# A change to a kernel

A Trainium2 kernel in Tile. Each change is traced through the code before it is run; then its result is given, and at the end why.

## The inputs

From the reference program:

~~~python
kernel_name = 'mk_adaln_d1_jaxref_r4_bd4b18'
~~~

The reference program's inputs, by name, type and shape:

~~~text
L0_attn_x: float32 [8, 1024, 256]
L0_attn_A: float32 [256, 256]
L0_attn_B: float32 [256, 256]
L0_attn_C: float32 [256, 256]
L0_attn_gamma: float32 [256]
L0_attn_beta: float32 [256]
L0_ffn_wf: float32 [256, 256]
L0_ffn_uf: float32 [256, 256]
L0_ffn_bf: float32 [256]
L0_ffn_wi: float32 [256, 256]
L0_ffn_ui: float32 [256, 256]
L0_ffn_bi: float32 [256]
L0_ffn_wc: float32 [256, 256]
L0_ffn_uc: float32 [256, 256]
L0_ffn_bc: float32 [256]
L0_ffn_wo: float32 [256, 256]
L0_ffn_uo: float32 [256, 256]
L0_ffn_bo: float32 [256]
L0_ffn_in_c: float32 [256]
L0_c: float32 [8, 256]
L0_wmod: float32 [256, 1536]
~~~

## The kernel

This version passes the check below. Parts that the changes do not touch are left out, as marked.

~~~python
from collections import deque
from contextlib import ExitStack
import concourse.bass as bass
import concourse.tile as tile
from concourse import mybir
from concourse.masks import make_identity
from concourse._compat import with_exitstack
F32 = mybir.dt.float32
I32 = mybir.dt.int32
AF = mybir.ActivationFunctionType
ALU = mybir.AluOpType
AX = mybir.AxisListType
PSUM = bass.MemoryType.PSUM
DRAM = bass.MemoryType.DRAM
P = 128
NB = 8
S = 1024
D = 256
KC = D // P
J = 16
L = S // J
WARM = 52
UNIT = 8
GROUP = 16
NGROUP = L // GROUP
TOL = 2.0 ** -20
EPS = 1e-5
IDLE = 3
FLOOR = 0.25
W32 = 32
Q = P // W32
@with_exitstack
def adaln_kernel(
    ctx: ExitStack,
    tc: tile.TileContext,
    x: bass.AP,
# ... lines 37 to 50 left out
    wo: bass.AP,
    uo: bass.AP,
    bo: bass.AP,
    in_c: bass.AP,
    c: bass.AP,
    wmod: bass.AP,
    out: bass.AP,
):
    nc = tc.nc
    ctx.enter_context(tc.manual_schedule())
    const = ctx.enter_context(tc.tile_pool(name="const", bufs=1))
    big = ctx.enter_context(tc.tile_pool(name="big", bufs=1))
    ld = ctx.enter_context(tc.tile_pool(name="ld", bufs=6))
    late = ctx.enter_context(tc.tile_pool(name="late", bufs=1))
    gates_p = ctx.enter_context(tc.tile_pool(name="gates_p", bufs=5))
    cpool = ctx.enter_context(tc.tile_pool(name="cpool", bufs=2))
    small = ctx.enter_context(tc.tile_pool(name="small", bufs=3))
    dram = ctx.enter_context(tc.tile_pool(name="dram", bufs=1, space=DRAM))
    psum = ctx.enter_context(tc.tile_pool(name="psum", bufs=1, space=PSUM))
    rings = {"rec": deque(["r0", "r1"]), "mm": deque(["m0", "m1", "m2"]), "gate": deque(["y0", "y1", "y2"])}
    def shaped(t, shape):
        n = 1
        for v in shape[1:]:
            n *= v
        t = t[: shape[0], :n]
        return t.rearrange("p (a b) -> p a b", a=shape[1]) if len(shape) == 3 else t
    def bank_at(place, shape, name):
        return shaped(psum.tile([P, 512], F32, tag=place, name=name), shape)
    def bank(shape, name, tag="mm"):
        ring = rings[tag]
        ring.rotate(-1)
        return bank_at(ring[-1], shape, name)
    def rec_bank(wide=False):
        return bank([P, KC, NB * J], "rec", "mm" if wide else "rec")
    def load_tile(name):
        return ld.tile([P, 2, D], F32, tag="ld", name=name)
    T = big.tile([P, KC, NB, L * J], F32, name="T")
    H = big.tile([P, KC, NB, L * J], F32, name="H")
    E = big.tile([P, KC, NB, J + 1], F32, name="E")
    def at_step(s):
        return slice(s * J, (s + 1) * J)
    idle = gates_p.tile([P, 2, D], F32, tag="gate", name="idle")
    nc.vector.memset(idle[:, 0, :], 0.0)
    idle_ps = bank([P, D], "idle_ps", "rec")
    def idle_mm():
        nc.tensor.matmul(idle_ps, idle[:, 0, :P], idle[:, 0, :], start=True, stop=True)
    for _ in range(IDLE):
        idle_mm()
    ident = const.tile([P, P], F32, name="ident")
    make_identity(nc, ident)
    mhalf = const.tile([P, 4], F32, name="mhalf")
    nc.gpsimd.memset(mhalf, -0.5)
    ones = const.tile([P, 1], F32, name="ones")
    nc.gpsimd.memset(ones, 1.0)
    nc.gpsimd.memset(E, 0.0)
    wT = {n: const.tile([P, KC, D], F32, name=f"{n}T") for n in
          ("A", "B", "C", "wf", "uf", "wi", "ui", "wc", "uc", "wo", "uo")}
    bias = {n: const.tile([P, KC], F32, name=f"{n}_col") for n in ("bf", "bi", "bc", "in_c")}
    first = {n: const.tile([P, KC], F32, name=f"{n}_first") for n in ("bf", "bi", "bc")}
    bo_bc = const.tile([P, D], F32, name="bo_bc")
    mods = const.tile([P, 4, NB], F32, name="mods")
    spare = const.tile([P, 6, 4, D], F32, name="spare")
    scT = const.tile([P, KC, NB], F32, name="scT")
    scR = const.tile([P, KC, P], F32, name="scR")
    rows = dram.tile([NB, 3, D], F32, name="rows")
    h1_rows = dram.tile([NB, S, D], F32, name="h1_rows")
    h2_rows = dram.tile([NGROUP * NB, Q, P, 2 * D // Q], F32, name="h2_rows")
    def unit_rows(t, b, u):
        rows = t[b].rearrange("(j s) d -> j s d", j=J)[:, u * UNIT : (u + 1) * UNIT]
        return rows if u >= 2 * (NGROUP - 1) else rows.rearrange("j s d -> s j d")
    def by_step(t):
        return t.rearrange("b (j s) d -> (b j) s d", j=J)
    def x_place(u):
        spots = {2: (0, 2), 3: (0, 3), 4: (1, 3)}
        if u == 0:
            return [gates_p.tile([P, 2, D], F32, tag="gate", name="x0") for _ in range(4)]
        if u == 1:
            return [cpool.tile([P, 2, D], F32, tag="c", name="x1") for _ in range(2)]
        if u in spots:
            k, pair = spots[u]
            t = H[:, k, :, pair * 2 * P : (pair + 1) * 2 * P]
        else:
            return [spare[:, 2 * (u - 5) + i] for i in range(2)]
        return [t[:, :4, :], t[:, 4:, :]]
    flat = spare[:, :3].rearrange("p u r d -> p (u r d)").rearrange("p (n m) -> p n m", m=P)
    sums = {n: flat[:, 4 * i : 4 * i + 4, :] for i, n in enumerate(("wi", "ui", "wc", "uc", "wf", "uf"))}
    h_sums = [spare[:, 3, 2 * i : 2 * i + 2, :].rearrange("p r (b m) -> p (r b) m", b=2) for i in range(2)]
    c_sums = spare[:, 4, 0:2, :].rearrange("p r (b m) -> p (r b) m", b=2)
    gb_rows = [spare[:, 4, 2 + i, :] for i in range(2)]
    ga_rows = [spare[:, 5, 2 * i : 2 * i + 2, :] for i in range(2)]
    def load_mod(col, queue):
        w = load_tile(f"wm_{col}")
        queue.dma_start(w, wmod[:, col * D : (col + 1) * D].rearrange("(k p) j -> p k j", p=P))
        return w
    def load_weight(src, name, queue):
        w = load_tile(f"{name}_nat")
        queue.dma_start(w, src.rearrange("(o p) i -> p o i", p=P))
        return w
    def silu_c():
        pair = load_tile("c_sb")
        c_sb, sig = pair[:NB, 0, :], pair[:NB, 1, :]
        nc.scalar.dma_start(c_sb, c)
        return c_sb, sig
    def silu_t(c_sb, sig):
        nc.scalar.activation(sig, c_sb, AF.Sigmoid)
        nc.vector.tensor_tensor(sig, c_sb, sig, ALU.mult)
        ps = bank([P, KC, NB], "scT_ps")
        for k in range(KC):
            nc.tensor.transpose(ps[:, k, :], sig[:, k * P : (k + 1) * P], ident[:NB, :NB])
        idle_mm()
        nc.vector.tensor_copy(
            scR.rearrange("p k (b j) -> p k b j", b=NB),
            ps.unsqueeze(3).to_broadcast([P, KC, NB, J]),
        )
        nc.scalar.copy(scT, ps)
    def mod_rows(w, i):
        ps = bank([P, D], f"row_ps_{i}", "gate")
        for k in range(KC):
            nc.tensor.matmul(ps, scR[:, k, :], w[:, k, :], start=(k == 0), stop=(k == KC - 1))
        if i == 0:
            nc.scalar.copy(row_mod[:, 0, :], ps)
        else:
            nc.scalar.add(row_mod[:, 1, :], ps, 1.0)
    def mod_cols(w, i, j0):
        ps = bank([P, 2, NB], f"mod_ps_{i}", "gate")
        for o in range(KC):
# ... lines 177 to 181 left out
            if o == KC - 1:
# ... lines 183 to 185 left out
                else:
                    nc.scalar.add(dst, ps, 1.0)
            yield 4
    def gate_rows(wa, wb, gm):
        ps = bank([NB, 2, D], "gate_ps", "rec")
        for g, w in enumerate((wa, wb)):
            for k in range(KC):
                nc.tensor.matmul(
                    ps[:, g, :], scT[:, k, :], w[:, k, :], start=(k == 0), stop=(k == KC - 1)
                )
        sgn, mag = load_tile("sgn")[:NB, :, :], load_tile("mag")[:NB, :, :]
        nc.vector.tensor_scalar(sgn, ps, 0.0, 2.0, ALU.is_ge, ALU.mult)
        nc.vector.tensor_scalar(sgn, sgn, -1.0, None, ALU.add)
# ... lines 199 to 207 left out
    def weight_sums(name):
        w, z = wT[name], sums[name]
        a11, a21, a12, a22 = (w[:, k, m * P : (m + 1) * P] for k in range(KC) for m in range(2))
        for dst, a, b, op in ((z[:, 0, :], a21, a22, ALU.add), (z[:, 1, :], z[:, 0, :], a11, ALU.subtract),
                              (z[:, 2, :], a11, a21, ALU.subtract), (z[:, 3, :], a12, z[:, 1, :], ALU.subtract)):
            nc.gpsimd.tensor_tensor(dst, a, b, op)
    def token_sums(engine, dst, v):
        engine.tensor_tensor(
            dst[:, 0:2, :], v[:, :, P:], v[:, 0, :].rearrange("p (n c) -> p n c", n=2), ALU.subtract
        )
        engine.tensor_tensor(dst[:, 2, :], v[:, 1, P:], dst[:, 0, :], ALU.subtract)
        engine.tensor_tensor(dst[:, 3, :], v[:, 1, :P], dst[:, 2, :], ALU.subtract)
    def transposed(name, w, tag, copy=None):
        ps = bank([P, KC, D], f"{name}_ps", tag)
        for k in range(KC):
            for o in range(KC):
                nc.tensor.transpose(
                    ps[:, k, o * P : (o + 1) * P], w[:, o, k * P : (k + 1) * P], ident
                )
            if k == KC - 1:
                (copy or nc.scalar.copy)(wT[name], ps)
            yield 2
    def whole(parts):
        for _ in parts:
            pass
# ... lines 233 to 247 left out
    def stats(dst, src, tag):
        st = small.tile([P, 6], F32, tag=f"st{tag}", name=f"st{tag}")
        nc.vector.bn_stats(st, src)
        nc.vector.bn_aggr(dst, st)
    def rstd_of(mv, n, tag):
        v = small.tile([P, n], F32, tag=f"v{tag}", name=f"v{tag}")
        nc.vector.tensor_scalar(v, mv[:, :, 1], EPS, None, ALU.add)
        r = small.tile([P, n], F32, tag=f"r{tag}", name=f"r{tag}", bufs=6)
        nc.gpsimd.tensor_tensor(r, v, mhalf[:, :n], ALU.pow)
        return r
    class FirstNorm:
        def __init__(self, keep=False):
            self.keep, self.tiles, self.ends, self.known, self.tp = keep, [], {}, {}, {}
        def load(self, s0, t):
            n = t.shape[1]
            nc.sync.dma_start(t, by_step(x)[:, s0 : s0 + n, :])
            self.tiles += [(s0 + q, t[:, q, :]) for q in range(n)]
            if self.keep:
                self.ends[s0 + n - 1] = (s0, t)
        def load_unit(self, u, parts=None):
            for i, t in enumerate(x_place(u)):
                if parts is None or i in parts:
                    self.load(u * UNIT + i * t.shape[1], t)
        def measure(self, i):
            if i >= len(self.tiles):
                return
            n = 2 if i < UNIT else 4
            if i % n == 0:
                self.mv = small.tile([P, 4, 2], F32, tag="mv1", name="mv1", bufs=6)[:, :n, :]
            stats(self.mv[:, i % n, :], self.tiles[i][1], "1")
            if i % n == n - 1:
                r = rstd_of(self.mv, n, "1")
                for q in range(n):
                    self.known[i - i % n + q] = (self.mv[:, q, 0:1], r[:, q : q + 1])
        def shift(self, i):
            if i >= len(self.tiles):
                return
            row, (m, r) = self.tiles[i][1], self.known.pop(i)
            nc.vector.scalar_tensor_tensor(
                row, row, m, row_mod[:, 1, :], ALU.subtract, ALU.mult
            )
            nc.vector.scalar_tensor_tensor(row, row, r, row_mod[:, 0, :], ALU.mult, ALU.add)
            if self.tiles[i][0] in self.ends:
                s0, t = self.ends[self.tiles[i][0]]
                nc.sync.dma_start(by_step(h1_rows)[:, s0 : s0 + t.shape[1], :], t)
        def turn(self, i):
            if i >= len(self.tiles):
                return
            tp = self.tp[i] = bank([P, KC, P], "tp1", "gate")
            for k in range(KC):
                nc.tensor.transpose(
                    tp[:, k, :], self.tiles[i][1][:, k * P : (k + 1) * P], ident
                )
        def place(self, i):
            if i in self.tp:
                nc.scalar.copy(T[:, :, :, at_step(self.tiles[i][0])], split(self.tp.pop(i)))
    def seed_b(s, wide=False):
        ps = rec_bank(wide)
        for k in range(KC):
            for m in range(KC):
                nc.tensor.matmul(
                    ps[:, m, :], wT["B"][:, k, m * P : (m + 1) * P], T[:, k, :, at_step(s)],
                    start=(k == 0 and m == 0), stop=False, skip_group_check=True,
                )
        return ps
    def seed_h(s):
        ps = rec_bank()
        nc.scalar.copy(split(ps), H[:, :, :, at_step(s)])
        return ps
    def split(ps):
        return ps.rearrange("p k (b j) -> p k b j", b=NB)
    def keep_b(ps, s):
        nc.scalar.copy(H[:, :, :, at_step(s)], split(ps))
    def add_a(ps, src):
        for k in range(KC):
            for m in range(KC):
                nc.tensor.matmul(
                    ps[:, m, :], wT["A"][:, k, m * P : (m + 1) * P], src[:, k, :, :],
                    start=False, stop=(k == KC - 1), skip_group_check=True,
                )
    starts, ends = E[:, :, :, 0:J], E[:, :, :, 1 : J + 1]
    class Sweep:
        def __init__(self, keep, direct=0):
            self.keep, self.direct, self.src, self.ps = keep, direct, starts, {}
            self.single = False
        def seed(self, s):
            if s < L and s not in self.ps:
                self.ps[s] = seed_b(s) if s < self.direct else seed_h(s)
        def step(self, s):
            ps = self.ps.pop(s)
            add_a(ps, self.src)
            if not self.single:
                self.seed(s + 1)
            if self.keep:
                dst = H[:, :, :, at_step(s)]
            elif s == L - 1:
                dst = ends
            else:
                dst = split(load_tile("h")[:, :, : NB * J])
            nc.scalar.activation(dst, split(ps), AF.Tanh)
            if self.single:
                self.seed(s + 1)
            self.src = dst
        def one_bank(self):
            self.single = True
            ring = rings["rec"]
            return ring.popleft()
    class Behind:
        def __init__(self):
            self.xt, self.py, self.r3, self.po, self.o = {}, {}, {}, {}, {}
            self.ct, self.ut, self.h1, self.turned, self.mv = {}, {}, {}, {}, {}
            self.act, self.half, self.gb, self.ga = {}, {}, {}, {}
            self.banks, self.late_act, self.y = {}, {}, {}
        def take_banks(self, other=None):
            self.other = other
            free = ["m0", "m1", "m2", other if other is not None else rings["rec"][-1]]
            self.banks = dict(zip(("py", "x2", "x1", "po"), free))
        def hand_back(self):
            return self.other
        def at(self, i):
            g, b = divmod(i, NB)
            return g, b, slice(g * 2 * P, (g + 1) * 2 * P)
        def load(self, i, halves=(0, 1), pool=None):
            g, b, _ = self.at(i)
            for name, to, src in (("xt", self.xt, x), ("h1", self.h1, h1_rows)):
                if i not in to:
                    if pool is None:
                        to[i] = load_tile(name)
                    else:
                        to[i] = pool.tile([P, 2, D], F32, tag="gate", name=name)
                for q in halves:
                    nc.sync.dma_start(to[i][:, q, :], unit_rows(src, b, 2 * g + q))
        def load_ga(self, i, place=None):
            g, b, _ = self.at(i)
            self.ga[i] = ga_rows[i % 2] if place is None else place
            nc.sync.dma_start(
                self.ga[i].rearrange("p a d -> p (a d)"),
                rows[b, 0:2, :].rearrange("a d -> (a d)").partition_broadcast(P),
            )
        def load_gb(self, i):
            g, b, _ = self.at(i)
            self.gb[i] = gb_rows[i % 2]
            nc.sync.dma_start(self.gb[i], rows[b, 2, :].partition_broadcast(P))
        def add_beta(self, i):
            g, b, _ = self.at(i)
            nc.gpsimd.tensor_tensor(
                self.xt[i], self.xt[i],
                self.ga[i][:, 1, :].unsqueeze(1).to_broadcast([P, 2, D]), ALU.add,
            )
        def reorder(self, i):
            g, b, cols = self.at(i)
            if g < NGROUP - 1:
                return
            for k in range(KC):
                nc.gpsimd.tensor_copy(
                    T[:, k, b, cols].rearrange("p (q j s) -> p q j s", q=2, j=J),
                    H[:, k, b, cols].rearrange("p (q s j) -> p q j s", q=2, j=J),
                )
        def project_seed(self, i):
            self.py[i, (0, 1)] = py = bank_at(self.banks["py"], [P, 2, D], "py")
            nc.scalar.copy(py, self.h1[i])
        def project(self, i, halves=(0, 1)):
            g, b, _ = self.at(i)
            h = T if g == NGROUP - 1 else H
            shape = [P, len(halves), D]
            seeded = (i, halves) in self.py
            if not seeded:
                self.py[i, halves] = (
                    bank_at(self.banks["py"], shape, "py") if self.banks else bank(shape, "py")
                )
            py = self.py[i, halves]
            for n, q in enumerate(halves):
                cq = slice((2 * g + q) * P, (2 * g + q + 1) * P)
                for k in range(KC):
                    nc.tensor.matmul(
                        py[:, n, :], h[:, k, b, cq], wT["C"][:, k, :],
                        start=(not seeded and n == 0 and k == 0), stop=(k == KC - 1),
                        skip_group_check=True,
                    )
                yield
            if not seeded:
                h1 = self.h1[i]
                nc.vector.tensor_tensor(
                    py, py, h1[:, halves[0] : halves[0] + len(halves), :], ALU.add
                )
        def norm_b(self, i, halves=(0, 1)):
            py, n = self.py.pop((i, halves)), len(halves)
            g, b, cols = self.at(i)
            mv = small.tile([P, 2, 2], F32, tag="mv2", name="mv2")[:, :n, :]
            for m in range(n):
                stats(mv[:, m, :], py[:, m, :], "2")
            self.half[i] = rstd_of(mv, n, "2")
            yield
            for m, q in enumerate(halves):
                nc.vector.scalar_tensor_tensor(
                    T[:, q, b, cols], py[:, m, :], mv[:, m, 0:1], self.ga[i][:, 0, :],
                    ALU.subtract, ALU.mult,
                )
        def norm_c(self, i, halves=(0, 1)):
            g, b, cols = self.at(i)
            n, xt, r = len(halves), self.xt[i], self.half.pop(i)
            places = [xt[:, q, :] if halves == (0,) else H[:, q, b, cols] for q in halves]
            for m, q in enumerate(halves):
                nc.vector.scalar_tensor_tensor(
                    places[m], T[:, q, b, cols], r[:, m : m + 1], xt[:, q, :], ALU.mult, ALU.add
                )
            yield
            mv3 = self.mv[i] = small.tile([P, 2, 2], F32, tag="mv3", name="mv3")[:, :n, :]
            for m, row in enumerate(places):
                stats(mv3[:, m, :], row, "3")
            self.half[i] = rstd_of(mv3, n, "3")
        def norm_d(self, i, halves=(0, 1)):
            n, mv3, r3 = len(halves), self.mv.pop(i), self.half.pop(i)
            nmr = small.tile([P, 2], F32, tag="nmr", name="nmr", bufs=6)[:, :n]
            nc.vector.scalar_tensor_tensor(nmr, mv3[:, :, 0], -1.0, r3, ALU.mult, ALU.mult)
            for m, q in enumerate(halves):
                self.r3[i, q] = (nmr[:, m : m + 1], r3[:, m : m + 1])
        def norms(self, i, halves=(0, 1)):
            whole(self.norm_b(i, halves))
            whole(self.norm_c(i, halves))
            self.norm_d(i, halves)
        def second_rows(self, i):
            g, b, cols = self.at(i)
            row = gates_p.tile([P, 2 * D], F32, tag="gate", name="row")
            for q in range(2):
                nmr, r3 = self.r3.pop((i, q))
                nc.scalar.activation(
                    row.rearrange("p (a q k f) -> p q k a f", a=Q, q=2, k=KC)[:, q],
                    H[:, q, b, cols].rearrange("p (k a f) -> p k a f", k=KC, a=Q),
                    AF.Identity, bias=nmr, scale=r3,
                )
            nc.sync.dma_start(
                h2_rows[i].rearrange("a p e -> p a e"), row.rearrange("p (a e) -> p a e", a=Q)
            )
        def near_rows(self, i):
            g, b, cols = self.at(i)
            for q in range(2):
                nmr, r3 = self.r3.pop((i, q))
                nc.scalar.activation(
                    T[:, q, b, cols], H[:, q, b, cols], AF.Identity, bias=nmr, scale=r3
                )
        def near(self, i):
            g, b, cols = self.at(i)
            tp = bank([P, KC, 2 * P], "tp2")
            for q in range(2):
                for k in range(KC):
                    nc.tensor.transpose(
                        tp[:, k, q * P : (q + 1) * P],
                        T[:, q, b, g * 2 * P + k * P : g * 2 * P + (k + 1) * P], ident,
                    )
            self.turned[i] = tp
            for k in range(KC):
                self.second(i, k)
        def second_back(self, i):
            g, b, cols = self.at(i)
            nc.sync.dma_start(
                T[:, :, b, cols],
                h2_rows[i].rearrange("a (m t) e -> (a m) (t e)", t=Q)
                .rearrange("p (c e) -> p c e", c=KC),
            )
        def second_turn(self, i, k):
            g, b, cols = self.at(i)
            if k == 0:
                self.turned[i] = gates_p.tile([P, KC, 2 * P], F32, tag="gate", name="turned")
            pieces = T[:, :, b, cols].rearrange("p c (t q k f) -> p k c t q f", t=2, q=2, k=KC)
            nc.vector.transpose(
                self.turned[i][:, k, :].rearrange("p (q m c t) -> p c t q m", q=2, m=W32, c=2),
                pieces[:, k],
            )
        def second(self, i, k):
            g, b, cols = self.at(i)
            nc.scalar.activation(
                T[:, k, b, cols], self.turned[i][:, k, :], AF.Identity,
                bias=mods[:, k, b : b + 1], scale=mods[:, 2 + k, b : b + 1],
            )
        def h_sum(self, i):
            g, b, cols = self.at(i)
            token_sums(nc.gpsimd, h_sums[i % 2], T[:, :, b, cols])
        names = (("wi", "ui", "bi", AF.Sigmoid), ("wc", "uc", "bc", AF.Tanh),
                 ("wf", "uf", "bf", AF.Sigmoid))
        def results(self, i):
            if i not in self.y:
                a, b, c = (bank_at(f"y{n}", [P, 2, 2 * P], f"y{n}") for n in range(3))
                self.y[i] = [(a[:, 0, :], b[:, 0, :]), (a[:, 1, :], b[:, 1, :]), (c[:, 0, :], c[:, 1, :])]
                self.whole_y = a, b, c
            return self.y[i]
        def gates_x(self, i, which):
            g, b, cols = self.at(i)
            y = self.results(i)
            for m in range(KC):
                for q in which:
                    for k in range(KC):
                        nc.tensor.matmul(
                            y[q][m], wT[self.names[q][0]][:, k, m * P : (m + 1) * P],
                            T[:, k, b, cols], start=(q == 0 or q == 2 and m == 0) and k == 0,
                            stop=(k == KC - 1), skip_group_check=True,
                        )
        M1, M2, M3, M4, M5, M6, M7 = (0, 0), (2, 2), (7, 3), (3, 7), (4, 4), (5, 6), (6, 5)
        def operand(self, i, state):
            g, b, cols = self.at(i)
            v = self.ct[g] if state else T[:, :, b, cols]
            z = c_sums if state else h_sums[i % 2]
            return [v[:, k, n * P : (n + 1) * P] for k in range(KC) for n in range(2)] + [
                z[:, n, :] for n in range(4)
            ]
        def product(self, i, n, state, which, dst, fresh=False):
            name = self.names[n][1 if state else 0]
            w, z = wT[name], sums[name]
            blocks = [w[:, k, m * P : (m + 1) * P] for k in range(KC) for m in range(2)] + [
                z[:, m, :] for m in range(4)
            ]
            nc.tensor.matmul(
                dst, blocks[which[0]], self.operand(i, state)[which[1]],
                start=fresh, stop=True, skip_group_check=True,
            )
        def gates(self, i):
# ... lines 564 to 571 left out
            ya, yb, yc = (t.rearrange("p n (r c) -> p n r c", r=2) for t in self.whole_y)
            def put(gates, state, which, place):
                for n in gates:
                    if place < 2:
                        dst = x_of[n][:, place, :]
                        self.product(i, n, state, which, dst, fresh=n // 2 not in begun)
                        begun.add(n // 2)
                    else:
                        m, half = divmod(place - 2, 2)
                        dst = y[n][m][:, half * P : (half + 1) * P]
                        self.product(i, n, state, which, dst)
            def both(gates, which, place):
                for state in parts:
                    put(gates, state, which, place)
            late_act = self.late_act[i] = gates_p.tile([P, KC, 2 * P], F32, tag="gate", name="act")
            kept = late_act.rearrange("p k (n c) -> p (k n) c", n=2)
            def views(gates, m, half):
                if len(gates) == 2:
                    return x2, (ya, yb)[m][:, :, half, :], kept[:, 0:2, :]
                return x1, yc[:, m : m + 1, half, :], kept[:, 2:3, :]
            def copy(gates, m):
                xs, block, twice = views(gates, m, 0)
                nc.scalar.copy(block, xs[:, :, 0, :])
                if m == 0:
                    nc.scalar.copy(twice, xs[:, :, 1, :])
            def add(gates, m):
                xs, block, twice = views(gates, m, 1)
                nc.vector.tensor_tensor(block, xs[:, :, 0, :], twice, ALU.add)
            for state in parts:
                for which, place in ((self.M1, 0), (self.M5, 1)):
                    for gates in (duo_, one):
                        put(gates, state, which, place)
            copy(duo_, 0)
            copy(one, 0)
# ... lines 606 to 609 left out
            yield "sums"
            add(duo_, 0)
            yield "sums"
            add(one, 0)
            both(duo_, self.M7, 0)
            both(one, self.M7, 0)
# ... lines 616 to 619 left out
            yield "last sums"
            add(duo_, 1)
            add(one, 1)
            yield "last"
            both(duo_, self.M4, 4)
            both(one, self.M3, 3)
            both(one, self.M4, 4)
        def gate_acts(self, i):
# ... lines 628 to 630 left out
            for n in range(3):
                if n == 2 and i in self.late_act:
                    act.append(self.late_act.pop(i))
                else:
                    act.append(gates_p.tile([P, KC, 2 * P], F32, tag="gate", name="act"))
# ... lines 636 to 643 left out
        def state(self, i):
            g, b, cols = self.at(i)
            ai, ag, af = self.act.pop(i)
            if b == 0:
                ct = self.ct[g] = cpool.tile([P, KC, 2 * P], F32, tag="c", name="ct")
                for m in range(KC):
                    nc.vector.scalar_tensor_tensor(
                        ct[:, m, :], af[:, m, :], bias["in_c"][:, m : m + 1], ai[:, m, :],
                        ALU.mult, ALU.add,
                    )
            else:
                ct = self.ct[g]
                nc.vector.tensor_tensor(af, af, ct, ALU.mult)
                nc.vector.tensor_tensor(ct, af, ai, ALU.add)
            if b < NB - 1:
                token_sums(nc.vector, c_sums, ct)
        def last_c(self, g, where):
            ct = self.ct.pop(g)
            pu = bank_at(where, [P, 2, D], "pu")
            for q in range(2):
                for k in range(KC):
                    nc.tensor.matmul(
                        pu[:, q, :], ct[:, k, q * P : (q + 1) * P], wT["uo"][:, k, :],
                        start=(q == 0 and k == 0), stop=(k == KC - 1), skip_group_check=True,
                    )
            ut = self.ut[g] = late.tile([P, 2, D], F32, tag="ut", name="ut")
            nc.vector.tensor_tensor(ut, pu, bo_bc.unsqueeze(1).to_broadcast([P, 2, D]), ALU.add)
        def out_mm(self, i, where=None, split=None):
            g, b, cols = self.at(i)
            po = self.po.setdefault(i, [])
            for q in range(2):
                cq = slice((2 * g + q) * P, (2 * g + q + 1) * P)
                if split is not None:
                    po.append(bank_at(split[q], [P, 2, D], "po"))
                elif where is not None:
                    po.append(po[0] if q else bank_at(where, [P, 2, D], "po"))
                for k in range(KC):
                    nc.tensor.matmul(
                        po[q][:, q, :], T[:, k, b, cq], wT["wo"][:, k, :],
                        start=(split is not None or where is not None) and k == 0,
                        stop=(k == KC - 1), skip_group_check=True,
                    )
                yield
        def out_seed(self, i):
            po = bank_at(self.banks["po"], [P, 2, D], "po")
            self.po[i] = [po, po]
            nc.scalar.copy(po, self.ut[i // NB])
        def out_tanh(self, i):
            o = self.o[i] = load_tile("o")
            nc.scalar.activation(o, self.po.pop(i)[0], AF.Tanh)
        def out_mul(self, i):
            o = self.o[i]
            row = self.gb.pop(i).unsqueeze(1).to_broadcast([P, 2, D])
            nc.vector.tensor_tensor(o, o, row, ALU.mult)
        def out_end(self, i):
            g, b, cols = self.at(i)
            nc.gpsimd.tensor_tensor(H[:, :, b, cols], H[:, :, b, cols], self.o.pop(i), ALU.add)
            for q in range(2):
                self.store(i, q, nc.sync)
        def store(self, i, q, queue):
            g, b, cols = self.at(i)
            queue.dma_start(unit_rows(out, b, 2 * g + q), H[:, q, b, cols])
        gb_all = T[:, 0, :, 0:D]
        def load_gb_all(self):
            for b in range(NB):
                nc.sync.dma_start(self.gb_all[:, b, :], rows[b, 2, :].partition_broadcast(P))
        def last_add(self, i, q=slice(0, 2)):
            part = self.po[i][q.start][:, q, :]
            nc.vector.tensor_tensor(part, part, self.ut[self.at(i)[0]][:, q, :], ALU.add)
            nc.scalar.activation(part, part, AF.Tanh)
        def last_mul(self, i):
            g, b, cols = self.at(i)
            po, row = self.po.pop(i), self.gb_all[:, b, :].unsqueeze(1)
            if i < NGROUP * NB - 1:
                o = load_tile("o")
                nc.vector.tensor_tensor(o, po[0], row.to_broadcast([P, 2, D]), ALU.mult)
                nc.gpsimd.tensor_tensor(H[:, :, b, cols], H[:, :, b, cols], o, ALU.add)
                self.store(i, 0, nc.sync)
                return
            halves = [(po[q][:, q, :], H[:, q, b, cols]) for q in range(2)]
            o = load_tile("o")
            nc.vector.tensor_tensor(o[:, 0, :], halves[0][0], row[:, 0, :], ALU.mult)
            nc.gpsimd.tensor_tensor(halves[0][1], halves[0][1], o[:, 0, :], ALU.add)
            self.store(i, 0, nc.sync)
            nc.vector.tensor_tensor(halves[1][0], halves[1][0], row[:, 0, :], ALU.mult)
            nc.vector.tensor_tensor(halves[1][1], halves[1][1], halves[1][0], ALU.add)
            self.store(i, 1, nc.scalar)
        def finish(self, i0, ready):
            n = NGROUP * NB
            b = self.banks
            places = deque([rings["rec"][0], b["py"]] + ["y0", "y1", "y2"] + [b["po"]])
            for i in range(i0 + 1, n - 1):
                whole(self.out_mm(i, places.popleft()))
            for i in range(i0, n + 1):
# ... lines 738 to 748 left out
                if i == n - 1:
                    self.last_add(i, slice(1, 2))
                    self.store(i - 2, 1, nc.scalar)
                    self.store(i - 1, 1, nc.sync)
        def run(self, sweep=None, make=None, compare=None, ready=lambda: None):
            n = NGROUP * NB
            lag = 3
            steps = deque(range(GROUP, L)) if sweep is not None else ()
            checks = []
            def step():
                if steps:
                    s = steps.popleft()
                    sweep.step(s)
                    if s == L - 1:
                        checks.append(compare())
            def have(i):
                return 0 <= i < n
            def whole_norms(i):
                whole(self.project(i, (1,)))
                g, b, cols = self.at(i)
                nc.gpsimd.tensor_copy(H[:, 0, b, cols], self.xt[i][:, 0, :])
                self.norms(i, (1,))
            def fill():
                for i in range(2):
                    step()
                    whole_norms(i)
                self.load(3)
                step()
                make(8)
                step()
                self.near_rows(0)
                make(8)
                step()
                self.near(0)
                whole(self.project(2))
                self.norms(2)
                self.load_ga(3)
                make(99)
                weight_sums("uf")
                self.gates_x(0, (0,))
                step()
                self.near_rows(1)
                self.gates_x(0, (1,))
                step()
                self.near(1)
                self.gates_x(0, (2,))
                self.add_beta(3)
                self.h_sum(1)
                step()
            def steps_of(t):
                if t < NB + lag:
                    return 3
                return 3 if t % NB == lag else 1
            if sweep is None:
                self.take_banks()
                self.load_ga(0)
                self.load(0)
                self.add_beta(0)
            else:
                fill()
                late_w = [(nm, load_weight(w, nm, nc.sync)) for nm, w in (("wo", wo), ("uo", uo))]
                self.take_banks(sweep.one_bank())
                rings["late"] = deque([self.banks["x2"], self.banks["x1"]])
            for t in range(0 if sweep is None else lag, n + lag):
                j, o = t - lag, t - lag - NB
                later, cur, far, turn = (have(i) for i in (t + 1, t, t - 1, t - 2))
                norm, first_slot = far, sweep is not None and t == lag
                if first_slot:
                    norm = turn = False
                if sweep is None and j == 0:
                    self.gates_x(0, (0, 1, 2))
                gates = self.gates(j) if j > 0 else iter(())
                project = self.project(t) if cur else iter(())
                places = {0: "", 1: "a", 2: "ad", 3: "abd", 4: "abcd"}[steps_of(t) if steps else 0]
                norm_b = self.norm_b(t - 1) if norm else iter(())
                norm_c = self.norm_c(t - 1) if norm else iter(())
                def step_at(place):
                    if place in places:
                        step()
                if later:
                    self.load(t + 1)
                outs = iter(())
                if have(o):
                    self.load_gb(o)
                    self.out_seed(o)
                    outs = self.out_mm(o)
                if t == 3 * NB:
                    self.load_gb_all()
                if j == 0:
                    self.gate_acts(j)
                    self.state(j)
                next(gates, None)
                if first_slot:
                    for nm, w in late_w:
                        whole(transposed(nm, w, "late"))
                        next(project)
                        step_at("ab"[nm == "uo"])
                elif j == 0:
                    pass
                else:
                    step_at("a")
                if not places:
                    next(outs, None)
                next(norm_b, None)
                next(norm_b, None)
                if cur and (t > lag or sweep is None and t > 0):
                    self.project_seed(t)
                if later:
                    self.load_ga(t + 1)
                if have(o - 1):
                    self.out_mul(o - 1)
                    self.out_end(o - 1)
                next(gates, None)
                if j % NB == 0:
                    if j > 0:
                        step_at("b")
                    next(gates, None)
                next(norm_c, None)
                if later:
                    self.add_beta(t + 1)
                    self.reorder(t + 1)
                if j % NB != 0:
                    next(gates, None)
                if turn:
                    self.second_turn(t - 2, 0)
                next(gates, None)
                if turn:
                    self.second_turn(t - 2, 1)
                    for k in range(KC):
                        self.second(t - 2, k)
                    self.h_sum(t - 2)
                next(gates, None)
                next(norm_c, None)
                if norm:
# ... lines 883 to 895 left out
                if far:
                    self.second_rows(t - 1)
                    self.second_back(t - 1)
                if have(o):
                    self.out_tanh(o)
                step_at("d")
                if j == n - 1:
                    whole(self.out_mm(o + 1, self.banks["x2"]))
                if have(j) and j % NB == NB - 1:
                    self.last_c(j // NB, self.banks["x1"] if j == n - 1 else self.banks["po"])
                if j == n - 1:
# ... lines 907 to 911 left out
    xs = [gates_p.tile([P, 2, D], F32, tag="gate", name="xs") for _ in range(2)]
    wm = {1: load_mod(1, nc.sync), 0: load_mod(0, nc.scalar)}
    norm.load(L - WARM, xs[0])
    nat = {"B": load_weight(B, "B", nc.sync)}
    norm.load(L - WARM + 2, xs[1])
    nat["A"] = load_weight(A, "A", nc.sync)
    nat["C"] = load_weight(C, "C", nc.sync)
    for half, more in enumerate(((("wi", wi), ("wc", wc)), (("wf", wf), ("ui", ui), ("uc", uc)))):
        norm.load_unit(2, (half,))
        for n, w in more:
            nat[n] = load_weight(w, n, nc.sync)
    for u in range(3, UNIT):
        norm.load_unit(u)
    silu_t(c_sb, sig)
    row_mod = late.tile([P, 2, D], F32, tag="ut", name="row_mod")
    def between(*names):
        for n in names:
            whole(transposed(n, nat[n], "rec"))
# ... lines 930 to 935 left out
    for i in range(2):
        norm.shift(i)
        norm.turn(i)
        if i == 0:
            between("C")
        norm.place(i)
    def gate_tables():
        wa, wb = load_mod(2, nc.sync), load_mod(5, nc.sync)
        gm = load_tile("gm")[:NB, :, :]
        nc.sync.dma_start(gm[:, 0, :], gamma.partition_broadcast(NB))
        nc.sync.dma_start(gm[:, 1, :], beta.partition_broadcast(NB))
        nc.sync.dma_start(bo_bc, bo.partition_broadcast(P))
        for n, v in (("bf", bf), ("bi", bi), ("bc", bc), ("in_c", in_c)):
            nc.sync.dma_start(bias[n], v.rearrange("(k p) -> p k", p=P))
        yield
        yield
        for _ in gate_rows(wa, wb, gm):
            yield
    def weights():
        todo = [("uf", uf), (3, None), (4, None), (None, None)]
        ahead = deque()
        def fetch():
            while todo and len(ahead) < 4:
                n, w = todo.pop(0)
                if n is None:
                    ahead.append((n, None))
                elif w is None:
                    ahead.append((n, load_mod(n, nc.sync)))
                else:
                    ahead.append((n, load_weight(w, n, nc.sync)))
        fetch()
        yield 0
        while ahead:
            n, w = ahead.popleft()
            if n is None:
                parts = first_bias()
            elif n in (3, 4):
# ... lines 973 to 977 left out
    def make(records):
        while records > 0:
            n = next(made, None)
            if n is None:
                return
            records -= n
    tables, made = gate_tables(), weights()
    def ahead(i):
        norm.shift(i + 4)
        norm.measure(i + 8)
    ps = {}
    for i in range(2):
# ... lines 990 to 994 left out
        if i == 1:
            norm.place(2)
        keep_b(ps[s], s)
        between(*(("wi", "wc"), ("wf", "ui", "uc"))[i])
# ... lines 999 to 1004 left out
    for s in range(L - WARM, L):
# ... lines 1006 to 1014 left out
        norm.turn(m + 3)
        norm.place(m + 3)
        ahead(m)
        if s + 2 < L:
# ... lines 1019 to 1024 left out
    for _ in tables:
        pass
    behind = Behind()
    for s in range(GROUP):
        sweep.step(s)
        norm.turn(WARM + 3 + s)
        norm.place(WARM + 3 + s)
        ahead(WARM + s)
        if s == 0:
            next(made)
        if s == 6:
            for i in range(3):
                behind.load_ga(i, spare[:, 3, 0:2, :] if i == 2 else None)
        if 1 <= s <= 5:
            weight_sums(("wi", "ui", "wc", "uc", "wf")[s - 1])
        if s == 5:
            for i in range(2):
                behind.load(i, (0,), gates_p)
        if s == UNIT:
            for i in range(2):
                behind.load(i, (1,))
            behind.add_beta(0)
            behind.load(2)
        if s in (10, 12):
            i = (s - 10) // 2
            whole(behind.project(i, (0,)))
            behind.norms(i, (0,))
            behind.add_beta(i + 1)
        elif s > 10:
            make(8 if s > 11 else 4)
    flag = const.tile([1, 1], I32, name="flag")
    def compare():
        diff, near = load_tile("diff"), load_tile("near")
        diff, near = (
            t.rearrange("p k d -> p (k d)")[:, : KC * NB * J].rearrange("p (a j) -> p a j", j=J)
            for t in (diff, near)
        )
        nc.vector.tensor_tensor(
            diff, H[:, :, :, at_step(L - 1)].rearrange("p k b j -> p (k b) j"),
            E[:, :, :, 1:].rearrange("p k b j -> p (k b) j"), ALU.subtract,
        )
        nc.vector.tensor_scalar(near, diff, TOL, None, ALU.is_le)
        nc.vector.scalar_tensor_tensor(near, diff, -TOL, near, ALU.is_ge, ALU.mult)
        count = small.tile([P, 1], F32, tag="count", name="count")
        nc.vector.tensor_reduce(count, near, AX.XY, ALU.add)
        yield
        total = bank_at(behind.banks["x1"], [1, 1], "total")
        nc.tensor.matmul(total, count, ones, start=True, stop=True)
        nc.vector.tensor_scalar(flag, total, float(P * KC * NB * J), None, ALU.not_equal)
    again = []
    def ready():
        again.append(nc.values_load(flag[0:1, 0:1], min_val=0, max_val=1))
        engines = [mybir.EngineType[n] for n in ("PE", "Activation", "DVE", "Pool", "SP")]
        tc.mark_branch_hint_location("again", "LikelyTaken", engines)
    behind.run(sweep, make, compare, ready)
    rings["rec"].append(behind.hand_back())
    with tc.If(again[0] == 0, preferred_fallthrough_block=False, label="again") as once:
        pass
    with once.Else():
        row_mod = late.tile([P, 2, D], F32, tag="ut", name="row_mod")
        for i in range(2):
            mod_rows(load_mod(i, nc.sync), i)
        for u in range(L // UNIT):
            redo = FirstNorm()
            for q in range(0, UNIT, 2):
                redo.load(u * UNIT + q, load_tile("xs"))
            for i in range(UNIT):
                redo.measure(i)
            for i in range(UNIT):
                redo.shift(i)
                redo.turn(i)
                redo.place(i)
            for s in range(u * UNIT, (u + 1) * UNIT):
                keep_b(seed_b(s), s)
# ... lines 1099 to 1105 left out
_INS = ['L0_attn_x', 'L0_attn_A', 'L0_attn_B', 'L0_attn_C', 'L0_attn_gamma', 'L0_attn_beta',
# ... lines 1107 to 1109 left out
_OUTS = [((NB, S, D), 'float32')]
def kernel(**inputs):
# ... lines 1112 to 1118 left out
    for name in _INS:
        a = _np.ascontiguousarray(inputs[name])
        arrays[f"in_{name}_dram"] = a
        args.append(nc.dram_tensor(f"in_{name}_dram", a.shape, _mybir.dt.from_np(a.dtype), kind="ExternalInput").ap())
    for i, (shape, dtype) in enumerate(_OUTS):
        dt = _mybir.dt.from_np(_np.dtype(dtype))
        args.append(nc.dram_tensor(f"out_{i}_dram", shape, dt, kind="ExternalOutput").ap())
# ... lines 1126 to 1131 left out
~~~

## The check

Each version is built for the chip and then run in the instruction-level simulator with its race detector on. The run must end, and the outputs must be finite and agree with the reference within bounds. A version can fail by a data race, a semaphore race, a deadlock, NaN or inf, wrong values, a read of memory that it has not written, or a refusal by the build. The simulator fills memory that was never written with NaN and refuses most reads of bytes that still belong to an earlier tile. Tile gives a tile its slot at its first write; tiles of one tag take their slots in the order in which the code first writes them, while other ready work may be reordered; a deadlock over slots is found when the kernel is built.

## Change 1, to the kernel above

~~~diff
--- before.py
+++ after.py
@@ -60,7 +60,7 @@
     ctx.enter_context(tc.manual_schedule())
     const = ctx.enter_context(tc.tile_pool(name="const", bufs=1))
     big = ctx.enter_context(tc.tile_pool(name="big", bufs=1))
-    ld = ctx.enter_context(tc.tile_pool(name="ld", bufs=6))
+    ld = ctx.enter_context(tc.tile_pool(name="ld", bufs=1))
     late = ctx.enter_context(tc.tile_pool(name="late", bufs=1))
     gates_p = ctx.enter_context(tc.tile_pool(name="gates_p", bufs=5))
     cpool = ctx.enter_context(tc.tile_pool(name="cpool", bufs=2))
@@ -82,8 +82,11 @@
         return bank_at(ring[-1], shape, name)
     def rec_bank(wide=False):
         return bank([P, KC, NB * J], "rec", "mm" if wide else "rec")
-    def load_tile(name):
-        return ld.tile([P, 2, D], F32, tag="ld", name=name)
+    places_ld = {"ld": deque(range(6))}
+    def load_tile(name, ring="ld"):
+        r = places_ld.get(ring, places_ld["ld"])
+        r.rotate(-1)
+        return ld.tile([P, 2, D], F32, tag=f"ld{r[-1]}", name=name)
     T = big.tile([P, KC, NB, L * J], F32, name="T")
     H = big.tile([P, KC, NB, L * J], F32, name="H")
     E = big.tile([P, KC, NB, J + 1], F32, name="E")
@@ -359,6 +362,8 @@
             self.act, self.half, self.gb, self.ga = {}, {}, {}, {}
             self.banks, self.late_act, self.y = {}, {}, {}
         def take_banks(self, other=None):
+            used = places_ld["ld"]
+            places_ld.update(xt=deque([used[0], used[1], used[4]]), h1=deque([used[2], used[5]]), o=deque([used[3]]))
             self.other = other
             free = ["m0", "m1", "m2", other if other is not None else rings["rec"][-1]]
             self.banks = dict(zip(("py", "x2", "x1", "po"), free))
@@ -372,18 +377,15 @@
             for name, to, src in (("xt", self.xt, x), ("h1", self.h1, h1_rows)):
                 if i not in to:
                     if pool is None:
-                        to[i] = load_tile(name)
+                        to[i] = load_tile(name, name)
                     else:
                         to[i] = pool.tile([P, 2, D], F32, tag="gate", name=name)
                 for q in halves:
                     nc.sync.dma_start(to[i][:, q, :], unit_rows(src, b, 2 * g + q))
-        def load_ga(self, i, place=None):
+        def load_ga(self, i, what, place=None):
             g, b, _ = self.at(i)
-            self.ga[i] = ga_rows[i % 2] if place is None else place
-            nc.sync.dma_start(
-                self.ga[i].rearrange("p a d -> p (a d)"),
-                rows[b, 0:2, :].rearrange("a d -> (a d)").partition_broadcast(P),
-            )
+            row = self.ga[i, what] = ga_rows[i % 2][:, what, :] if place is None else place[:, what, :]
+            nc.sync.dma_start(row, rows[b, what, :].partition_broadcast(P))
         def load_gb(self, i):
             g, b, _ = self.at(i)
             self.gb[i] = gb_rows[i % 2]
@@ -392,7 +394,7 @@
             g, b, _ = self.at(i)
             nc.gpsimd.tensor_tensor(
                 self.xt[i], self.xt[i],
-                self.ga[i][:, 1, :].unsqueeze(1).to_broadcast([P, 2, D]), ALU.add,
+                self.ga[i, 1].unsqueeze(1).to_broadcast([P, 2, D]), ALU.add,
             )
         def reorder(self, i):
             g, b, cols = self.at(i)
@@ -440,7 +442,7 @@
             yield
             for m, q in enumerate(halves):
                 nc.vector.scalar_tensor_tensor(
-                    T[:, q, b, cols], py[:, m, :], mv[:, m, 0:1], self.ga[i][:, 0, :],
+                    T[:, q, b, cols], py[:, m, :], mv[:, m, 0:1], self.ga[i, 0],
                     ALU.subtract, ALU.mult,
                 )
         def norm_c(self, i, halves=(0, 1)):
@@ -689,7 +691,7 @@
             self.po[i] = [po, po]
             nc.scalar.copy(po, self.ut[i // NB])
         def out_tanh(self, i):
-            o = self.o[i] = load_tile("o")
+            o = self.o[i] = load_tile("o", "o")
             nc.scalar.activation(o, self.po.pop(i)[0], AF.Tanh)
         def out_mul(self, i):
             o = self.o[i]
@@ -782,7 +784,8 @@
                 self.near(0)
                 whole(self.project(2))
                 self.norms(2)
-                self.load_ga(3)
+                self.load_ga(3, 1)
+                self.load_ga(3, 0)
                 make(99)
                 weight_sums("uf")
                 self.gates_x(0, (0,))
@@ -801,8 +804,10 @@
                 return 3 if t % NB == lag else 1
             if sweep is None:
                 self.take_banks()
-                self.load_ga(0)
-                self.load(0)
+                for i in range(2):
+                    self.load_ga(i, 1)
+                    self.load(i)
+                self.load_ga(0, 0)
                 self.add_beta(0)
             else:
                 fill()
@@ -825,7 +830,8 @@
                 def step_at(place):
                     if place in places:
                         step()
-                if later:
+                if first_slot:
+                    self.load_ga(t + 1, 1)
                     self.load(t + 1)
                 outs = iter(())
                 if have(o):
@@ -854,7 +860,7 @@
                 if cur and (t > lag or sweep is None and t > 0):
                     self.project_seed(t)
                 if later:
-                    self.load_ga(t + 1)
+                    self.load_ga(t + 1, 0)
                 if have(o - 1):
                     self.out_mul(o - 1)
                     self.out_end(o - 1)
@@ -867,6 +873,9 @@
                 if later:
                     self.add_beta(t + 1)
                     self.reorder(t + 1)
+                if have(t + 2):
+                    self.load_ga(t + 2, 1)
+                    self.load(t + 2)
                 if j % NB != 0:
                     next(gates, None)
                 if turn:
@@ -1034,7 +1043,8 @@
             next(made)
         if s == 6:
             for i in range(3):
-                behind.load_ga(i, spare[:, 3, 0:2, :] if i == 2 else None)
+                for what in (1, 0):
+                    behind.load_ga(i, what, spare[:, 3, 0:2, :] if i == 2 else None)
         if 1 <= s <= 5:
             weight_sums(("wi", "ui", "wc", "uc", "wf")[s - 1])
         if s == 5:
@@ -1054,7 +1064,7 @@
             make(8 if s > 11 else 4)
     flag = const.tile([1, 1], I32, name="flag")
     def compare():
-        diff, near = load_tile("diff"), load_tile("near")
+        diff, near = load_tile("diff", "h1"), load_tile("near", "h1")
         diff, near = (
             t.rearrange("p k d -> p (k d)")[:, : KC * NB * J].rearrange("p (a j) -> p a j", j=J)
             for t in (diff, near)
@@ -1078,6 +1088,7 @@
         tc.mark_branch_hint_location("again", "LikelyTaken", engines)
     behind.run(sweep, make, compare, ready)
     rings["rec"].append(behind.hand_back())
+    places_ld["ld"] = deque(range(6))
     with tc.If(again[0] == 0, preferred_fallthrough_block=False, label="again") as once:
         pass
     with once.Else():
~~~

### Trace

1. The diff, in order.
- Pool `ld` goes from 6 buffers of one tag to 1 buffer of each of six tags, `ld0` to `ld5`.
- `load_tile` takes a ring name and tags the tile with the ring's new last entry.
- `take_banks` adds rings: `xt` = used[0], used[1], used[4]; `h1` = used[2], used[5]; `o` = used[3].
- `load` uses rings `xt` and `h1`. `load_ga` is split into row 0 (gamma side) and row 1 (beta side). `add_beta`, `norm_b` and `out_tanh` follow.
- `fill`, the redo prologue and the loop change their loads: `load(t+1)` stays only in the first slot, and `load(t+2)` with `load_ga(t+2, 1)` comes after `add_beta(t+1)`.
- The pre-run `load_ga` calls are split. `compare` takes `diff` and `near` from ring `h1`. The ring `ld` is reset before the If.

2. Space. A tile [P, 2, D] in F32 is 2048 bytes per partition. Six buffers of one tag and six tags of one buffer are both 12288 bytes, so the space does not grow.

3. Row loads. `rows[b, what, :]` broadcast over P has 256 elements, and so has `ga_rows[i % 2][:, what, :]`. `add_beta` reads key `(i, 1)` and `norm_b` reads key `(i, 0)`. Items 0 to 2 get both before the run, item 3 in `fill`, and item 4 gets row 1 in the first slot and row 0 after `norm_b`. In a middle trip t=12, row 1 of item 14 overwrites item 12's row 1, whose reader `add_beta(12)` was traced at t=11. Row 0 of item 13 overwrites item 11's, whose reader is `norm_b(11)`, just traced. Every key has a writer before its reader, and the access history orders the reuse.

4. Which slots does `take_banks` see? The last visible calls of `load_tile` are xt2, h1_2, xt3, h1_3, wo, uo. The rotation leaves the oldest first, so used[0..5] would hold those six in that order. `first_bias` is left out, so this rests on it loading nothing. The first slot, t=3, then puts xt4 over xt2 (finished in `fill`) and h1_4 over xt3, which `norm_c(3)` still reads at t=4.

5. Does h1_4 over xt3 close a cycle? The sync queue would stand at the h1_4 DMA. `add_beta(4)` needs row 1 and xt4, both issued ahead of it. At t=4 the vector queue runs `norm_b(3)`, then the first part of `norm_c(3)`, then `add(duo_, 0)`. These need ga[3], py(3), xt3 and scalar copies traced before `project_seed(4)`. The scalar copy in `project_seed(4)` waits for h1_4, but the printed part of `norm_c(3)` does not wait for that copy. So the DMA is late, and no cycle shows here.

6. Steady loop, ring by ring. At t=4: xt6 goes to used[4], where wo was turned in the first slot; h1_6 goes to used[2], read by `project_seed(4)` a few lines earlier. At t=5, xt7 goes to used[0] after `norm_c(4)` has read xt4. In general xt[t+2] replaces xt[t-1] and h1[t+2] replaces h1[t], both already read in the code. At t=31 and beyond, `have(t + 2)` is false from t=30 on, as n=32. The `o` ring has one slot: `out_end(o-1)` precedes `out_tanh(o)` in each slot. These rings close.

7. After `load(t+2)`, both h1 slots hold unread tiles: h1[t+1] and h1[t+2]. That makes `compare` the place to test. `load_tile("diff", "h1")` takes the older of the two, h1[t+1], and `near` takes h1[t+2].

8. When does `compare` run? The sweep has steps 16 to 63, 48 of them. `fill` takes 8. t=3 to 10 take 3 each, 24, giving 32. t=11 takes 3 (35), t=12 to 18 take 7 (42), t=19 takes 3 (45), and t=20, 21, 22 take one each. So s=63 falls at t=22, place "a", and `checks.append(compare())` only makes a generator there.

9. Where is it first advanced? The line is not printed. It cannot be late: `compare` reads `H[:, :, :, at_step(L - 1)]`, columns 1008 to 1023, and `norm_c(24)` at t=25 begins to overwrite group 3's columns of H. The slot body shows no advance in its printed lines, so the place left is the omitted block after `if norm:`. That block stands after `load(t+2)` in the slot. The diff has no hunk there.

10. Take t=22. `load(23)` was issued at t=21 and `load(24)` in this slot. Their h1 tiles fill used[2] and used[5]. The vector instruction writing `diff` needs h1[23]'s slot. Does anything read h1[23] before it? No: its reader is `nc.scalar.copy(py, self.h1[i])` in `project_seed(23)`, at t=23. For t=23 or 24 as the place of advance, the same holds one item on.

11. Can that scalar copy run while `diff` waits? It writes py in bank m0, whose tag has one buffer. The previous tile py(22) is read by `norm_b(22)`: `stats(mv[:, m, :], py[:, m, :], "2")` and the subtract, on the vector engine at t=23, behind `diff`. The Trainium skill states that VectorE's queue is strict FIFO, and `tc.manual_schedule()` suggests that the written order is kept. So `diff` waits for h1[23]'s release, the release waits for `project_seed(23)`, that waits for py(22)'s release, and this waits for `norm_b(22)`, queued behind `diff`. The cycle is closed. In the old code the six-slot ring reached older tiles first and allowed only one item of prefetch.

12. Remaining places. `last_mul` takes `o` from the ring `ld` when xt and h1 tiles are spent. The redo path reloads items 0 and 1 before its loop. At its t=0, h1_2 waits for the add of `project(0)` later in that slot, which does not need that DMA. The ring reset only renames an order. No further fault shows.

13. Weighing. The row split and the steady rings hold. The early h1_4 placement costs time but shows no cycle. The `compare` tiles take two slots that both hold unread h1 tiles, and the wait runs through a bank whose release stands behind it on the vector queue. The forecast is a slot deadlock found at build. The doubt is the omitted line that advances `compare`, and whether the builder would move `norm_b(22)` ahead.

Verdict before the run: it deadlocks (chance of passing: 17 in 100).

### Result

The version deadlocked.

~~~text
DeadlockException: Deadlock detected!
Tile diff_4907 (needed by I-4909, InstTensorTensor from kernel.py::1072) is waiting for a slot of tag 'ld0' of pool 'ld' (bufs=1); all of that tag's slots are held by h1_4685.
Tile py_4961 (needed by I-4962, InstTensorCopy from kernel.py::410) is waiting for a slot of tag 'm0' of pool 'psum' (bufs=1); all of that tag's slots are held by py_4810.
If the tiles on a line above must be live at the same time, raise bufs= for their tag or give some of them another tag.
  line 1137, in kernel: with _tile.TileContext(nc) as tc:
~~~

## Trying a fix

Steps 7, 10 and 11 found it. `diff_4907` waits for tag `ld0`, held by the unread `h1_4685`; `py_4961`, needed by `project_seed`, waits for `m0`, held by `py_4810`. The comparison needs scratch outside ring `h1`; the `o` slot is already spent where `compare` likely advances.

~~~diff
--- before.py
+++ after.py
@@ -1065,8 +1065,8 @@
     flag = const.tile([1, 1], I32, name="flag")
     def compare():
-        diff, near = load_tile("diff", "h1"), load_tile("near", "h1")
+        pair = load_tile("diff", "o")
         diff, near = (
-            t.rearrange("p k d -> p (k d)")[:, : KC * NB * J].rearrange("p (a j) -> p a j", j=J)
-            for t in (diff, near)
+            pair[:, k, :].rearrange("p (a j) -> p a j", j=J)
+            for k in range(2)
         )
         nc.vector.tensor_tensor(
~~~

Each operand has 2 * 8 * 16 = 256 elements, so both fit the two halves of one tile. `out_end(o - 1)` last reads the previous `o` tile before the omitted block, and `tensor_reduce` finishes with the new one before the yield, ahead of `out_tanh(o)`. No slot is added and ring `h1` keeps its order. The risk is the left-out advance of `compare`, or a later fault in the tail that the build had not reached. Chance of passing: 85 in 100.

The patched version passed the check.

The run confirms that the build orders every tile and that the outputs agree; the patched version was not run on a chip. It cures the fault: no unread h1 slot is asked for. It gives up some freedom: `diff` waits for the add in `out_end(o - 1)`, and `out_tanh(o)` for `tensor_reduce`. The try guessed at the left-out line that advances `compare`; the pass fits that guess without showing the line.

## Why change 1 failed

The rule is from the code and the message: where `tc.manual_schedule()` keeps the written order, a tile cannot wait for a slot whose release stands behind its own first writer.

Before the change, one tag with `bufs=6` let a tile take any freed slot. With h1 fetched one item ahead, at the place that step 9 infers, three tiles still had readers to come in the code (two xt, one h1), which left three slots for the two tiles of `compare`.

On a chip. The build stops while the instructions are being ordered, so no program exists and nothing reaches a chip.

The trace in hindsight. The forecast was right. Steps 7 to 11 decided it, and the cycle in step 11 is the one whose two slot waits are reported; the link through `norm_b` comes from the code.

A statement of step 11 is false. Step 11: "the six-slot ring reached older tiles first". One tag with six buffers hands out any freed slot. Strict age order would have met an unread xt, whose reader `norm_c` was still to come.

The sum in step 8 is right: 8 + 24 + 3 + 7 + 3 + 3 = 48, ending at t=22. It also rests on left-out lines: the printed loop calls `step_at("b")` only where `j % NB == 0` with `j > 0`, or in the first slot, so the third step of each of t=4 to 10 must be in a part that is not shown. Step 9 inferred the place of advance from left-out lines. That `diff` rather than `near` is blamed supports a place after `load(t + 2)`; the exact slot stays likely. Step 4 rested on the unseen `first_bias`. The placement of h1_4 over xt3 that steps 4 and 5 describe was left in the patched version, which passed.

The results do not show whether the simulated run took the redo path of step 12.

To carry over. When a shared pool tag is split into fixed single-buffer tags, or a load moves one item earlier, count the unread tiles in each tag at every rare borrower such as `compare`. Then check whether the release of the borrowed slot depends on work queued behind the borrower's first write.
